# A change to a kernel

A Trainium2 kernel in raw Bass. Each change is traced through the code before it is run; then its result is given, and at the end why.

## The inputs

From the reference program:

~~~python
kernel_name = 'mk_cond_resid_d2_seqx_r4_0cd306'
~~~

The reference program's inputs, by name, type and shape:

~~~text
x: float32 [128, 64, 512]
itok_B_0_7: int32 [128]
fside_8xS_0: float32 [8, 64]
itok_B_0_6: int32 [128]
L0_cond_weights: float32 [8, 64, 64]
L1_cond_W: float32 [512, 512]
L1_cond_A: float32 [8, 16, 512]
L1_cond_Bm: float32 [8, 512, 16]
L1_cond_scalings: float32 [8]
~~~

## The kernel

This version passes the check below. Lines that stand in the diff are not repeated here, as marked.

~~~python
from contextlib import ExitStack
import concourse.bass as bass
from concourse import mybir
F32 = mybir.dt.float32
F32R = mybir.dt.float32r
I32 = mybir.dt.int32
ALU = mybir.AluOpType
ACT = mybir.ActivationFunctionType
AX_X = mybir.AxisListType.X
ds = bass.ds
def cond_residual_layers(nc, x, subject, bias, adapter, w, W, A, Bm, scal, out):
    B, C, T = x.shape
    S = w.shape[0]
    K, R, _ = A.shape
    P = 128
    TC = T // P
    G = 4
    GR = G * R
    assert 2 * C == P and T % P == 0 and T * 4 == 2048 and GR <= 64 and K == S == 8
    PAIRS_MIN = B // 2
    PAIRS = (B + K) // 2
    SLOTS = 2 * PAIRS
# ... lines 23 to 28 stand in the diff
    MID = HEAD + BODY * BODIES
    TAIL = PAIRS - 4
    assert PAIRS_MIN // K == 8 and MID == 52 and TAIL % 4 == 0
    with ExitStack() as ctx:
        def sb(name, shape, dt=F32):
            return ctx.enter_context(nc.sbuf_tensor(name, shape, dt))
        def sem(name):
            return ctx.enter_context(nc.semaphore(name))
# ... lines 37 to 47 stand in the diff
        p_all = sb("p_all", [P, S, C])
        bias_all = sb("bias_all", [P, S, C])
        p_pair = sb("p_pair", [P, XR, P])
        bias_pair = sb("bias_pair", [P, XR, P])
# ... lines 52 to 64 stand in the diff
        ids_i = sb("ids_i", [P, 2], I32)
# ... lines 66 to 77 stand in the diff
        small = sb("small", [P, 4])
        place = sb("place", [P, SLOTS])
        place2 = sb("place2", [P, SLOTS])
        spare = sb("spare", [P, SPARE])
        table = sb("table", [1, PAIRS * 8], I32)
# ... lines 83 to 88 stand in the diff
        bias_in = sem("bias_in")
        bnat_in = sem("bnat_in")
        scal_in = sem("scal_in")
# ... lines 92 to 110 stand in the diff
        m_summed = sem("m_summed")
        m_added = sem("m_added")
        m_hi_ready = sem("m_hi_ready")
        m_ready = sem("m_ready")
        x_in = [sem(f"x_in{i}") for i in range(XR)]
        pair_ready = sem("pair_ready")
        l0_done = sem("l0_done")
        x1_ready = sem("x1_ready")
        x1_hi_ready = sem("x1_hi_ready")
        x1_lo_ready = sem("x1_lo_ready")
        l1_done = sem("l1_done")
        out_ready = sem("out_ready")
        even_out = [sem(f"even_out{i}") for i in range(OR)]
        odd_out = [sem(f"odd_out{i}") for i in range(OR)]
        def at_least(eng, s, v):
            if not isinstance(v, int) or v > 0:
                eng.wait_ge(s, v)
        def pairs(eng, step):
            for j in range(HEAD):
                step(j, j, None)
            with eng.Fori(0, BODIES) as n:
                for u in range(BODY):
                    step(n * BODY + (HEAD + u), (HEAD + u) % 8, n)
            for j in range(MID, MID + 4):
                step(j, j % 8, None)
            with eng.Fori(0, (TAIL - MID - 4) // 4) as q:
                for u in range(4):
                    step(q * 4 + (MID + 4 + u), u, None)
            for j in range(TAIL, PAIRS):
                step(j, j % 8, None)
        def tile_of(j, u, n):
            if u % 2:
                return None
            if n is not None:
                return (n + 1, u // 2) if u >= 4 else (n + 2, u // 2)
            if isinstance(j, int) and j < 7 * 8:
# ... lines 147 to 153 stand in the diff
        @block.sync
        def _(sp):
# ... lines 156 to 206 stand in the diff
        @block.gpsimd
        def _(pool):
            nc.gpsimd.iota(iota_i[:], [[1, SLOTS]], base=0, channel_multiplier=0).then_inc(consts, 1)
            nc.gpsimd.iota(pid_i[:], [[0, 1]], base=0, channel_multiplier=1).then_inc(consts, 1)
            nc.gpsimd.memset(ones[:], 1.0).then_inc(consts, 1)
            nc.gpsimd.memset(ident[:], 0.0).then_inc(consts, 1)
            nc.gpsimd.memset(p_pair[:], 0.0).then_inc(consts, 1)
            pool.wait_ge(consts, 5)
            nc.gpsimd.affine_select(out=before[:], in_=ones[:], compare_op=ALU.is_gt, fill=0.0, base=0,
                                    pattern=[[1, P]], channel_multiplier=-1).then_inc(consts, 1)
            nc.gpsimd.affine_select(out=ident[:], in_=ident[:], compare_op=ALU.not_equal, fill=1.0, base=0,
                                    pattern=[[-1, P]], channel_multiplier=1).then_inc(consts, 1)
            nc.gpsimd.memset(neg[:], 0.0).then_inc(consts, 1)
            pool.wait_ge(consts, 8)
            nc.gpsimd.affine_select(out=neg[:, 0:1], in_=neg[:, 0:1], compare_op=ALU.is_gt, fill=-1.0,
                                    base=2 * R, pattern=[[0, 1]], channel_multiplier=-1).then_inc(consts, 1)
            nc.gpsimd.affine_select(out=neg[:, 1:2], in_=neg[:, 1:2], compare_op=ALU.is_gt, fill=-1.0,
                                    base=R, pattern=[[0, 1]], channel_multiplier=-1).then_inc(consts, 1)
            pool.wait_ge(consts, 10)
            nc.gpsimd.affine_select(out=neg[:, 1:2], in_=neg[:, 1:2], compare_op=ALU.is_gt, fill=0.0,
                                    base=2 * R, pattern=[[0, 1]], channel_multiplier=-1).then_inc(consts, 1)
# ... lines 228 to 247 stand in the diff
                                          .rearrange("p s d -> p (s d)")).then_inc(pair_ready, 1)
                at_least(pool, pair_ready, j * 4)
                place_p(1)
                pool.wait_ge(pair_ready, j * 4 + 1)
                place_p(0)
# ... lines 253 to 350 stand in the diff
                nc.vector.tensor_tensor(x1[:, u % 2], ps[:, u % 2, :].rearrange("p (c n) -> p c n", c=TC),
                                        bias_pair[:, u % XR, :].unsqueeze(1).to_broadcast([P, TC, P]),
                                        ALU.add).then_inc(x1_ready, 1)
            def x1_split(j, u):
# ... lines 355 to 428 stand in the diff
            pe.wait_ge(oh_ready, 1)
# ... lines 430 to 456 stand in the diff
                pe.wait_ge(pair_ready, j * 4 + 4)
                at_least(pe, x1_ready, j - 1)
                for c in range(TC):
# ... lines 460 to 497 stand in the diff
_OUTS = [((128, 64, 512), 'float32')]
def kernel(**inputs):
    import numpy as _np
    import concourse.bacc as _bacc
    from concourse import mybir as _mybir
    from concourse.bass_utils import run_bass_kernel_spmd as _run
    nc = _bacc.Bacc("TRN2", target_bir_lowering=False, num_devices=1)
    arrays, args = {}, []
    for name in _INS:
        a = _np.ascontiguousarray(inputs[name])
        arrays[f"in_{name}_dram"] = a
        args.append(nc.dram_tensor(f"in_{name}_dram", a.shape, _mybir.dt.from_np(a.dtype), kind="ExternalInput").ap())
    for i, (shape, dtype) in enumerate(_OUTS):
        dt = _mybir.dt.from_np(_np.dtype(dtype))
        args.append(nc.dram_tensor(f"out_{i}_dram", shape, dt, kind="ExternalOutput").ap())
    cond_residual_layers(nc, *args)
    r = _run(nc, [arrays], core_ids=[0])
    return r.results[0]["out_0_dram"]
~~~

## The check

Each version is built for the chip and then run in the instruction-level simulator with its race detector on. The run must end, and the outputs must be finite and agree with the reference within bounds. A version can fail by a data race, a semaphore race, a deadlock, NaN or inf, wrong values, a read of memory that it has not written, or a refusal by the build. The simulator fills memory that was never written with NaN and refuses most reads of bytes that still belong to an earlier tile.

## Change 1, to the kernel above

~~~diff
--- before.py
+++ after.py
@@ -23,6 +23,8 @@
     SPARE = SLOTS - B
     XR = 4
     OR = 4
+    AHEAD = 3
+    W_BATCH, W_AHEAD, W_SUBJECT, W_PLACE = 0, 2, 4, 6
     HEAD = 4
     BODY = 8
     BODIES = (PAIRS_MIN - 16) // BODY
@@ -37,11 +39,11 @@
         m_hi = sb("m_hi", [P, K * TC * T], F32R)
         m_lo = sb("m_lo", [P, K * TC * T], F32R)
         wt = sb("wt", [P, TC, T])
-        b_parts = sb("b_parts", [GR, K * T], F32R)
-        b_f = sb("b_f", [GR, 2, T])
+        b_parts = sb("b_parts", [P, T], F32R)
         a_f = sb("a_f", [GR, T])
-        a_parts = sb("a_parts", [GR, T], F32R)
-        b_dup = sb("b_dup", [P, 2, TC, G, R])
+        a_parts = sb("a_parts", [P, T], F32R)
+        b_nat = sb("b_nat", [P, K, TC * R])
+        b_dup = sb("b_dup", [P, TC, P // R, R])
         x_ring = sb("x_ring", [P, XR, T])
         o_ring = sb("o_ring", [P, OR, T])
         w_nat = o_ring
@@ -52,13 +54,12 @@
         x1 = sb("x1", [P, 2, TC, P])
         x1_hi = sb("x1_hi", [P, 2, TC, P], F32R)
         x1_lo = sb("x1_lo", [P, 2, TC, P], F32R)
-        m_f = sb("m_f", [P, T])
-        b_nat = m_f[:].rearrange("p (k c r) -> p k c r", k=K, c=TC)
+        m_f = sb("m_f", [P, 2, T])
         ident = sb("ident", [P, P])
         before = sb("before", [P, P])
         ones = sb("ones", [P, P])
-        scal_all = sb("scal_all", [GR, K])
-        neg = sb("neg", [GR, 2])
+        scal_all = sb("scal_all", [P, K])
+        neg = sb("neg", [P, 2])
         iota_i = sb("iota_i", [P, SLOTS], I32)
         iota = sb("iota", [P, SLOTS])
         pid_i = sb("pid_i", [P, 1], I32)
@@ -66,12 +67,12 @@
         ids = sb("ids", [P, 2])
         vals = sb("vals", [P, 3])
         onehot = sb("onehot", [P, K])
-        cr = sb("cr", [P, 2, K])
         cnt_i = sb("cnt_i", [P, 2, K], I32)
         padded = sb("padded", [P, K])
         key = sb("key", [P, K])
         prec = sb("prec", [P, K, K])
         prec_n = sb("prec_n", [P, K, K])
+        at_place = sb("at_place", [P, K, K])
         start = sb("start", [P, K])
         quant = sb("quant", [P, 4, K])
         quant_b = sb("quant_b", [P, 4])
@@ -83,6 +84,7 @@
         order = sb("order", [1, K], I32)
         order_f = sb("order_f", [1, K])
         ps = ctx.enter_context(nc.psum_tensor("ps", [P, 8, 512], F32))
+        b_turned_at = ps[:, 6, :].rearrange("p (c n) -> p n c", c=TC)
         ids_in = sem("ids_in")
         w_in = sem("w_in")
         w0_in = sem("w0_in")
@@ -92,19 +94,22 @@
         consts = sem("consts")
         p_ready = sem("p_ready")
         dve_step = sem("dve_step")
-        act_step = sem("act_step")
         oh_ready = sem("oh_ready")
         counted = sem("counted")
         place_ready = sem("place_ready")
         tabled = sem("tabled")
-        table_ready = sem("table_ready")
+        order_ready = sem("order_ready")
+        batches_ready = sem("batches_ready")
+        others_ready = sem("others_ready")
         wt_turned = sem("wt_turned")
+        wt_copied = sem("wt_copied")
         wt_ready = sem("wt_ready")
+        b_nat_ready = sem("b_nat_ready")
         b_dupped = sem("b_dupped")
         b_turned = sem("b_turned")
-        b_scaled = sem("b_scaled")
         b_rounded = sem("b_rounded")
         b_ready = sem("b_ready")
+        warmed = sem("warmed")
         a_in = sem("a_in")
         a_rounded = sem("a_rounded")
         a_ready = sem("a_ready")
@@ -147,7 +152,16 @@
                 return 1 + j // 8, u // 2
             return None
         def makes_parts(j, u, n):
-            return n + 2 if n is not None and u == 7 else None
+            if n is None:
+                return 1 if isinstance(j, int) and j == 0 else None
+            return n + 2 if u == 7 else None
+        def turns_b(j, u, n):
+            if n is None:
+                return 1 if isinstance(j, int) and j == 0 else None
+            return n + 2 if u == 5 else None
+        def words(eng, regs, where, most):
+            eng.load(regs, where)
+            return [eng.snap(r, min_val=0, max_val=most) for r in regs]
         def after(j, u, each):
             return j * (each // XR) + (each - each // XR * (u % XR))
         block = ctx.enter_context(nc.Block())
@@ -156,51 +170,39 @@
             with nc.allow_non_contiguous_dma(reason="indices, one per partition"):
                 sp.dma_start(ids_i[:, 0:1], adapter.rearrange("(b a) -> b a", a=1)).then_inc(ids_in, 16)
                 sp.dma_start(ids_i[:, 1:2], subject.rearrange("(b a) -> b a", a=1)).then_inc(ids_in, 16)
-            sp.dma_start(w_nat[:], W.rearrange("(c p) t -> p c t", p=P)).then_inc(w_in, 16)
-            sp.dma_start(m_f[:].rearrange("p (k n) -> p k n", k=K), Bm.rearrange("k (p c) r -> p k (c r)", c=TC)).then_inc(bnat_in, 16)
             for half in range(2):
                 sp.dma_start(p_all[C * half:C * half + C], w.rearrange("s c d -> c s d")).then_inc(w0_in, 16)
-            sp.dma_start(scal_all[:], scal.rearrange("(a k) -> a k", a=1).to_broadcast([GR, K])).then_inc(scal_in, 16)
             sp.dma_start(bias_all[:], bias.rearrange("s d -> (s d)").rearrange("(a n) -> a n", a=1)
                          .to_broadcast([P, S * C]).rearrange("p (s d) -> p s d", s=S)).then_inc(bias_in, 16)
+            regs = [sp.alloc_register(f"sp_word{i}") for i in range(4)]
             def load_a(i):
-                k = sp.value_load(order[0:1, ds(i, 1)], min_val=0, max_val=K - 1)
+                k, = words(sp, regs[:1], order[0:1, ds(i, 1)], K - 1)
                 at_least(sp, a_ready, i)
                 for g in range(G):
                     sp.dma_start(a_f[R * g:R * g + R, :], A[ds(k, 1)].rearrange("k r t -> (k r) t")
                                  ).then_inc(a_in, 16)
-            def batch(j, half):
-                return sp.value_load(table[0:1, ds(j * 8 + half, 1)], min_val=0, max_val=B - 1)
-            def load_x(j, slot):
-                b = [batch(j, half) for half in range(2)]
+            def load_x(j, slot, b):
                 at_least(sp, l0_done, j - XR + 1)
                 for half in range(2):
-                    sp.dma_start(x_ring[C * half:C * half + C, slot, :], x[ds(b[half], 1)].rearrange("b c t -> (b c) t")
-                                 ).then_inc(x_in[slot], 16)
-            def store(b, slot, half, done):
-                sp.dma_start(out[ds(b, 1)].rearrange("b c t -> (b c) t"),
-                             o_ring[C * half:C * half + C, slot, :]).then_inc(done[slot], 16)
-            sp.wait_ge(table_ready, 1)
+                    sp.dma_start(x_ring[C * half:C * half + C, slot, :], x[ds(b[half], 1)]
+                                 .rearrange("b c t -> (b c) t")).then_inc(x_in[slot], 16)
+            sp.wait_ge(order_ready, 1)
             load_a(0)
-            for j in range(XR):
-                load_x(j, j)
+            sp.wait_ge(batches_ready, 1)
+            for j in range(AHEAD):
+                load_x(j, j, words(sp, regs[:2], table[0:1, j * 8:j * 8 + 2], B - 1))
             load_a(1)
             def step(j, u, n):
                 if n is not None and u == HEAD:
                     load_a(n + 2)
-                even = batch(j, 0)
-                odd = batch(j - 1, 1) if not isinstance(j, int) or j > 0 else None
+                more = not isinstance(j, int) or j + AHEAD < PAIRS
+                b = words(sp, regs[:4 if more else 1], table[0:1, ds(j * 8, 4 if more else 1)], B - 1)
                 sp.wait_ge(out_ready, j + 1)
-                store(even, u % OR, 0, even_out)
-                if not isinstance(j, int) or j > 0:
-                    sp.wait_ge(even_out[(u - 1) % OR], after(j - 1, u - 1, 16))
-                    store(odd, (u - 1) % OR, 1, odd_out)
-                if not isinstance(j, int) or j + XR < PAIRS:
-                    load_x(j + XR, u % XR)
+                sp.dma_start(out[ds(b[0], 1)].rearrange("b c t -> (b c) t"),
+                             o_ring[0:C, u % OR, :]).then_inc(even_out[u % OR], 16)
+                if more:
+                    load_x(j + AHEAD, (u + AHEAD) % XR, b[W_AHEAD:W_AHEAD + 2])
             pairs(sp, step)
-            odd = batch(PAIRS - 1, 1)
-            sp.wait_ge(even_out[(PAIRS - 1) % OR], 16 * (PAIRS // OR))
-            store(odd, (PAIRS - 1) % OR, 1, odd_out)
             for slot in range(OR):
                 sp.wait_ge(even_out[slot], 16 * (PAIRS // OR))
                 sp.wait_ge(odd_out[slot], 16 * (PAIRS // OR))
@@ -228,20 +230,36 @@
             pool.wait_ge(consts, 11)
             nc.gpsimd.affine_select(out=neg[:, 1:2], in_=neg[:, 1:2], compare_op=ALU.is_gt, fill=-1.0,
                                     base=3 * R, pattern=[[0, 1]], channel_multiplier=-1).then_inc(consts, 1)
+            nc.gpsimd.memset(b_dup[:], 0.0).then_inc(consts, 1)
+            pool.wait_ge(consts, 13)
+            nc.gpsimd.memset(a_parts[GR:P, :].bitcast(F32), 0.0).then_inc(consts, 1)
+            pool.wait_ge(consts, 14)
             pool.wait_ge(bnat_in, 16)
-            for k in range(K):
-                at_least(pool, b_turned, k - 1)
-                nc.gpsimd.tensor_copy(b_dup[:, k % 2], b_nat[:, k].unsqueeze(2).to_broadcast([P, TC, G, R])
-                                      ).then_inc(b_dupped, 1)
-            pool.wait_ge(b_dupped, K)
+            pool.wait_ge(scal_in, 16)
+            nc.gpsimd.tensor_tensor(b_nat[:], b_nat[:], scal_all[:].unsqueeze(2).to_broadcast([P, K, TC * R]),
+                                    ALU.mult).then_inc(b_nat_ready, 1)
+            pool.wait_ge(b_nat_ready, 1)
+            regs = [pool.alloc_register(f"pool_word{i}") for i in range(2)]
+            def dup_b(i):
+                k, = words(pool, regs[:1], order[0:1, ds(i, 1)], K - 1)
+                at_least(pool, b_turned, i)
+                nc.gpsimd.tensor_copy(b_dup[:, :, 0:G, :], b_nat[:, ds(k, 1), :].rearrange("p k (c r) -> p (k c) r", c=TC)
+                                      .unsqueeze(2).to_broadcast([P, TC, G, R])).then_inc(b_dupped, 1)
+            pool.wait_ge(order_ready, 1)
+            dup_b(0)
+            for c in range(TC):
+                pool.wait_ge(wt_copied, c + 1)
+                nc.gpsimd.tensor_tensor(wt[:, c, c * P:c * P + P], wt[:, c, c * P:c * P + P], ident[:],
+                                        ALU.add).then_inc(wt_ready, 1)
+            pool.wait_ge(wt_ready, TC)
+            pool.wait_ge(b_dupped, 1)
             pool.wait_ge(p_ready, 2)
             pool.wait_ge(bias_in, 16)
-            pool.wait_ge(table_ready, 1)
+            pool.wait_ge(others_ready, 2)
             def step(j, u, n):
                 slot = u % XR
                 at_least(pool, x1_ready, j - XR + 1)
-                s = [pool.value_load(table[0:1, ds(j * 8 + 2 + half, 1)], min_val=0, max_val=S - 1)
-                     for half in range(2)]
+                s = words(pool, regs, table[0:1, ds(j * 8 + W_SUBJECT, 2)], S - 1)
                 def place_p(half):
                     rows = slice(C * half, C * half + C)
                     nc.gpsimd.tensor_copy(p_pair[rows, slot, rows], p_all[rows, ds(s[half], 1), :]
@@ -253,98 +271,106 @@
                 for half in range(2):
                     nc.gpsimd.tensor_copy(bias_pair[:, slot, C * half:C * half + C], bias_all[:, ds(s[half], 1), :]
                                           .rearrange("p s d -> p (s d)")).then_inc(pair_ready, 1)
+                if n is not None and u == HEAD:
+                    dup_b(n + 2)
+                if n is None and isinstance(j, int) and j == 1:
+                    dup_b(1)
             pairs(pool, step)
         @block.vector
         def _(dve):
             steps = [0]
-            def link(ins):
+            def did(ins):
                 steps[0] += 1
                 ins.then_inc(dve_step, 1)
-                dve.wait_ge(dve_step, steps[0])
+                return steps[0]
+            def need(number):
+                dve.wait_ge(dve_step, number)
+            def tt(o, a, b, op):
+                return did(nc.vector.tensor_tensor(o, a, b, op))
+            counts, earlier = ps[:, 0, 0:K], ps[:, 0, K:2 * K]
+            over_k = [P, K, K]
             dve.wait_ge(consts, 2)
+            iota_done = did(nc.vector.tensor_copy(iota[:], iota_i[:]))
             dve.wait_ge(ids_in, 32)
-            nc.vector.tensor_copy(iota[:], iota_i[:]).then_inc(dve_step, 1)
-            nc.vector.tensor_copy(vals[:, 0:1], pid_i[:]).then_inc(dve_step, 1)
-            steps[0] += 2
-            link(nc.vector.tensor_copy(ids[:], ids_i[:]))
-            nc.vector.tensor_copy(vals[:, 1:2], ids[:, 1:2]).then_inc(dve_step, 1)
-            steps[0] += 1
+            need(did(nc.vector.tensor_copy(ids[:], ids_i[:])))
             nc.vector.tensor_scalar(onehot[:], iota[:, 0:K], ids[:, 0:1], None, ALU.is_equal).then_inc(oh_ready, 1)
+            did(nc.vector.tensor_copy(vals[:, 0:1], pid_i[:]))
+            did(nc.vector.tensor_copy(vals[:, 1:2], ids[:, 1:2]))
             dve.wait_ge(counted, 1)
-            link(nc.vector.tensor_copy(cr[:], ps[:, 0, 0:2 * K].rearrange("p (a k) -> p a k", a=2)))
-            link(nc.vector.tensor_copy(cnt_i[:, 0], cr[:, 0, :]))
-            link(nc.vector.tensor_scalar(cnt_i[:, 1], cnt_i[:, 0], 1, None, ALU.bitwise_and))
-            link(nc.vector.tensor_copy(quant[:, 2, :], cnt_i[:, 1]))
-            link(nc.vector.tensor_tensor(padded[:], cr[:, 0, :], quant[:, 2, :], ALU.add))
-            link(nc.vector.scalar_tensor_tensor(out=key[:], in0=padded[:], scalar=float(K), in1=iota[:, 0:K],
-                                                op0=ALU.mult, op1=ALU.subtract))
-            link(nc.vector.tensor_tensor(prec[:], key[:].unsqueeze(1).to_broadcast([P, K, K]),
-                                         key[:].unsqueeze(2).to_broadcast([P, K, K]), ALU.is_gt))
-            link(nc.vector.tensor_tensor(prec_n[:], prec[:], padded[:].unsqueeze(1).to_broadcast([P, K, K]),
-                                         ALU.mult))
-            link(nc.vector.tensor_reduce(start[:], prec_n[:], AX_X, ALU.add))
-            link(nc.vector.tensor_reduce(quant[:, 1, :], prec[:], AX_X, ALU.add))
-            link(nc.vector.tensor_tensor(quant[:, 0, :], start[:], cr[:, 1, :], ALU.add))
-            link(nc.vector.tensor_tensor(quant[:, 3, :], cr[:, 0, :], cr[:, 1, :], ALU.subtract))
-            link(nc.vector.tensor_tensor(prec_n[:], quant[:, 1, :].unsqueeze(1).to_broadcast([P, K, K]),
-                                         iota[:, 0:K].unsqueeze(2).to_broadcast([P, K, K]), ALU.is_equal))
-            link(nc.vector.tensor_tensor(prec_n[:], prec_n[:], iota[:, 0:K].unsqueeze(1).to_broadcast([P, K, K]),
-                                         ALU.mult))
-            link(nc.vector.tensor_reduce(order_f[:], prec_n[0:1], AX_X, ALU.add))
-            link(nc.vector.tensor_copy(order[:], order_f[:]))
-            link(nc.vector.tensor_tensor(quant[:], quant[:], onehot[:].unsqueeze(1).to_broadcast([P, 4, K]),
-                                         ALU.mult))
-            link(nc.vector.tensor_reduce(quant_b[:], quant[:], AX_X, ALU.add))
-            link(nc.vector.tensor_copy(vals[:, 2:3], quant_b[:, 1:2]))
-            link(nc.vector.tensor_scalar(small[:, 0:1], quant_b[:, 0:1], 1.0, None, ALU.add))
-            link(nc.vector.scalar_tensor_tensor(out=small[:, 1:2], in0=quant_b[:, 3:4], scalar=1.0,
-                                                in1=quant_b[:, 2:3], op0=ALU.is_equal, op1=ALU.mult))
-            link(nc.vector.tensor_reduce(small[:, 2:3], padded[:], AX_X, ALU.add))
-            link(nc.vector.tensor_scalar(place[:], iota[:], quant_b[:, 0:1], None, ALU.is_equal))
-            link(nc.vector.tensor_scalar(place2[:], iota[:], small[:, 0:1], small[:, 1:2], ALU.is_equal, ALU.mult))
-            link(nc.vector.tensor_tensor(place[:], place[:], place2[:], ALU.add))
-            link(nc.vector.tensor_scalar(spare[:], iota[:, B:SLOTS], small[:, 2:3], None, ALU.is_ge))
-            link(nc.vector.tensor_tensor(spare[:], spare[:], place[:, 0:SPARE], ALU.mult))
+            key_done = did(nc.vector.scalar_tensor_tensor(out=key[:], in0=counts, scalar=float(K), in1=iota[:, 0:K],
+                                                          op0=ALU.mult, op1=ALU.subtract))
+            cnt_done = did(nc.vector.tensor_copy(cnt_i[:, 0], counts))
+            need(key_done)
+            prec_done = tt(prec[:], key[:].unsqueeze(1).to_broadcast(over_k), key[:].unsqueeze(2).to_broadcast(over_k),
+                           ALU.is_gt)
+            need(cnt_done)
+            odd_done = did(nc.vector.tensor_scalar(cnt_i[:, 1], cnt_i[:, 0], 1, None, ALU.bitwise_and))
+            need(prec_done)
+            place_of_done = did(nc.vector.tensor_reduce(quant[:, 1, :], prec[:], AX_X, ALU.add))
+            need(odd_done)
+            padded_done = tt(padded[:], counts, cnt_i[:, 1], ALU.add)
+            need(place_of_done)
+            at_done = tt(at_place[:], quant[:, 1, :].unsqueeze(1).to_broadcast(over_k),
+                         iota[:, 0:K].unsqueeze(2).to_broadcast(over_k), ALU.is_equal)
+            need(padded_done)
+            prec_n_done = tt(prec_n[:], prec[:], padded[:].unsqueeze(1).to_broadcast(over_k), ALU.mult)
+            need(at_done)
+            at_done = tt(at_place[:], at_place[:], iota[:, 0:K].unsqueeze(1).to_broadcast(over_k), ALU.mult)
+            need(prec_n_done)
+            start_done = did(nc.vector.tensor_reduce(start[:], prec_n[:], AX_X, ALU.add))
+            need(at_done)
+            order_done = did(nc.vector.tensor_reduce(order_f[:], at_place[0:1], AX_X, ALU.add))
+            need(start_done)
+            tt(quant[:, 0, :], start[:], earlier, ALU.add)
+            need(order_done)
+            nc.vector.tensor_copy(order[:], order_f[:]).then_inc(order_ready, 1)
+            did(nc.vector.tensor_copy(quant[:, 2, :], cnt_i[:, 1]))
+            need(did(nc.vector.scalar_tensor_tensor(out=quant[:, 3, :], in0=earlier, scalar=-1.0, in1=cnt_i[:, 0],
+                                                    op0=ALU.mult, op1=ALU.add)))
+            need(tt(quant[:], quant[:], onehot[:].unsqueeze(1).to_broadcast([P, 4, K]), ALU.mult))
+            need(did(nc.vector.tensor_reduce(quant_b[:], quant[:], AX_X, ALU.add)))
+            flag_done = did(nc.vector.scalar_tensor_tensor(out=small[:, 0:1], in0=quant_b[:, 3:4], scalar=1.0,
+                                                           in1=quant_b[:, 2:3], op0=ALU.is_equal, op1=ALU.mult))
+            from_done = did(nc.vector.tensor_scalar(place2[:], iota[:], quant_b[:, 0:1], None, ALU.is_ge))
+            need(flag_done)
+            last_done = tt(small[:, 1:2], small[:, 0:1], quant_b[:, 0:1], ALU.add)
+            total_done = did(nc.vector.tensor_reduce(small[:, 2:3], padded[:], AX_X, ALU.add))
+            did(nc.vector.tensor_copy(vals[:, 2:3], quant_b[:, 1:2]))
+            need(last_done)
+            need(did(nc.vector.scalar_tensor_tensor(out=place[:], in0=iota[:], scalar=small[:, 1:2], in1=place2[:],
+                                                    op0=ALU.is_le, op1=ALU.mult)))
+            need(did(nc.vector.scalar_tensor_tensor(out=spare[:], in0=iota[:, B:SLOTS], scalar=small[:, 2:3],
+                                                    in1=place[:, 0:SPARE], op0=ALU.is_ge, op1=ALU.mult)))
             nc.vector.tensor_tensor(place[:, B:SLOTS], place[:, B:SLOTS], spare[:], ALU.add).then_inc(place_ready, 1)
-            dve.wait_ge(tabled, 1)
-            tab = table[:].rearrange("a (j e) -> a j e", e=8)
-            for m in range(2):
-                nc.vector.tensor_copy(tab[:, :, 2 * m:2 * m + 2], ps[0:1, 1, m * SLOTS:(m + 1) * SLOTS]
-                                      .rearrange("a (j h) -> a j h", h=2)).then_inc(dve_step, 1)
-                steps[0] += 1
-            nc.vector.tensor_copy(tab[:, :, 4:5], ps[0:1, 1, 2 * SLOTS:3 * SLOTS]
-                                  .rearrange("a (j h) -> a j h", h=2)[:, :, 0:1]).then_inc(dve_step, 1)
-            steps[0] += 1
-            dve.wait_ge(dve_step, steps[0])
-            nc.vector.memset(small[:, 3:4], 0.0).then_inc(table_ready, 1)
             dve.wait_ge(w0_in, 32)
             dve.wait_ge(consts, 7)
             for half in range(2):
                 rows = slice(C * half, C * half + C)
                 nc.vector.tensor_tensor(p_all[rows], p_all[rows], ident[rows, rows].unsqueeze(1)
                                         .to_broadcast([C, S, C]), ALU.add).then_inc(p_ready, 1)
-            for c in range(TC):
-                dve.wait_ge(wt_turned, c + 1)
-                link(nc.vector.tensor_copy(wt[:, c, :], ps[:, 4 + c, :]))
-                nc.vector.tensor_tensor(wt[:, c, c * P:c * P + P], wt[:, c, c * P:c * P + P], ident[:],
-                                        ALU.add).then_inc(wt_ready, 1)
+            dve.wait_ge(tabled, 1)
+            rows_of = table[:].rearrange("a (j e) -> a j e", e=8)
+            batches = ps[0:1, 1, 0:SLOTS].rearrange("a (j h) -> a j h", h=2)
+            did(nc.vector.tensor_copy(rows_of[:, :, W_BATCH:W_BATCH + 2], batches))
+            need(did(nc.vector.tensor_copy(rows_of[:, 0:PAIRS - AHEAD, W_AHEAD:W_AHEAD + 2], batches[:, AHEAD:, :])))
+            nc.vector.memset(small[:, 3:4], 0.0).then_inc(batches_ready, 1)
             def a_split(i):
                 dve.wait_ge(a_rounded, i + 1)
-                nc.vector.scalar_tensor_tensor(out=a_parts[:], in0=a_parts[:], scalar=neg[:, 0:1], in1=a_f[:],
+                nc.vector.scalar_tensor_tensor(out=a_parts[0:GR, :], in0=a_parts[0:GR, :], scalar=neg[0:GR, 0:1], in1=a_f[:],
                                                op0=ALU.mult, op1=ALU.add).then_inc(a_ready, 1)
-            def b_split(k):
-                dve.wait_ge(b_rounded, k + 1)
-                cols = b_parts[:, k * T:(k + 1) * T]
-                nc.vector.scalar_tensor_tensor(out=cols, in0=cols, scalar=neg[:, 1:2], in1=b_f[:, k % 2, :],
+            def b_split(i):
+                dve.wait_ge(b_rounded, i + 1)
+                nc.vector.scalar_tensor_tensor(out=b_parts[:], in0=b_parts[:], scalar=neg[:, 1:2], in1=b_turned_at,
                                                op0=ALU.mult, op1=ALU.add).then_inc(b_ready, 1)
             def m_add(t, chunk):
                 dve.wait_ge(m_summed, t + 1)
-                at_least(dve, m_ready, t)
-                nc.vector.tensor_tensor(m_f[:], ps[:, 4 + chunk % 2, :], wt[:, chunk, :], ALU.add).then_inc(m_added, 1)
-            def m_split(t):
+                at_least(dve, m_ready, t - 1)
+                nc.vector.tensor_tensor(m_f[:, chunk % 2], ps[:, 4 + chunk % 2, :], wt[:, chunk, :],
+                                        ALU.add).then_inc(m_added, 1)
+            def m_split(t, chunk):
                 dve.wait_ge(m_hi_ready, t + 1)
                 cols = ds(t * T, T) if not isinstance(t, int) else slice(t * T, t * T + T)
-                nc.vector.tensor_tensor(m_lo[:, cols], m_f[:], m_hi[:, cols], ALU.subtract).then_inc(m_ready, 1)
+                nc.vector.tensor_tensor(m_lo[:, cols], m_f[:, chunk % 2], m_hi[:, cols], ALU.subtract).then_inc(m_ready, 1)
             def x1_add(j, u):
                 dve.wait_ge(l0_done, j + 1)
                 at_least(dve, x1_lo_ready, j - 1)
@@ -355,74 +381,105 @@
                 dve.wait_ge(x1_hi_ready, j + 1)
                 nc.vector.tensor_tensor(x1_lo[:, u % 2], x1[:, u % 2], x1_hi[:, u % 2],
                                         ALU.subtract).then_inc(x1_lo_ready, 1)
-            dve.wait_ge(consts, 12)
-            for k in range(K):
-                b_split(k)
-                if k == 0:
-                    a_split(0)
+            dve.wait_ge(consts, 14)
+            a_split(0)
+            b_split(0)
             dve.wait_ge(wt_ready, TC)
-            for c in range(TC):
-                m_add(c, c)
-                m_split(c)
-            a_split(1)
+            m_add(0, 0)
+            m_add(1, 1)
+            m_split(0, 0)
+            m_add(2, 2)
             x1_add(0, 0)
+            m_split(1, 1)
             x1_split(0, 0)
+            m_add(3, 3)
+            m_split(2, 2)
+            m_split(3, 3)
             def step(j, u, n):
                 if not isinstance(j, int) or j + 1 < PAIRS:
                     x1_add(j + 1, u + 1)
                     x1_split(j + 1, u + 1)
-                if u % 2 and tile_of(j - 1, u - 1, n):
-                    order_at, chunk = tile_of(j - 1, u - 1, n)
-                    m_split(order_at * TC + chunk)
-                if tile_of(j, u, n):
-                    order_at, chunk = tile_of(j, u, n)
-                    m_add(order_at * TC + chunk, chunk)
                 if makes_parts(j, u, n) is not None:
                     a_split(makes_parts(j, u, n))
+                    b_split(makes_parts(j, u, n))
+                if u % 2 and tile_of(j - 1, u - 1, n):
+                    place_at, chunk = tile_of(j - 1, u - 1, n)
+                    m_split(place_at * TC + chunk, chunk)
+                if tile_of(j, u, n):
+                    place_at, chunk = tile_of(j, u, n)
+                    m_add(place_at * TC + chunk, chunk)
             pairs(dve, step)
         @block.scalar
         def _(act):
+            act.dma_start(b_nat[:], Bm.rearrange("k (p c) r -> p k (c r)", c=TC)).then_inc(bnat_in, 16)
+            act.dma_start(scal_all[:], scal.rearrange("(a k) -> a k", a=1).to_broadcast([P, K])).then_inc(scal_in, 16)
+            act.dma_start(w_nat[:], W.rearrange("(c p) t -> p c t", p=P)).then_inc(w_in, 16)
+            reg = act.alloc_register("act_word")
+            act.wait_ge(consts, 3)
+            nc.scalar.activation(x1[:, 0, 0, 0:1], ones[:, 0:1], ACT.Copy).then_inc(warmed, 1)
             def a_round(i):
                 act.wait_ge(a_in, 16 * G + i * (16 * G))
                 at_least(act, m_summed, i * TC)
-                nc.scalar.activation(a_parts[:], a_f[:], ACT.Copy).then_inc(a_rounded, 1)
-            def m_round(t):
+                nc.scalar.activation(a_parts[0:GR, :], a_f[:], ACT.Copy).then_inc(a_rounded, 1)
+            def b_round(i):
+                act.wait_ge(b_turned, i + 1)
+                at_least(act, m_summed, i * TC)
+                nc.scalar.activation(b_parts[:], b_turned_at, ACT.Copy).then_inc(b_rounded, 1)
+            def m_round(t, chunk):
                 act.wait_ge(m_added, t + 1)
                 cols = ds(t * T, T) if not isinstance(t, int) else slice(t * T, t * T + T)
-                nc.scalar.activation(m_hi[:, cols], m_f[:], ACT.Copy).then_inc(m_hi_ready, 1)
+                nc.scalar.activation(m_hi[:, cols], m_f[:, chunk % 2], ACT.Copy).then_inc(m_hi_ready, 1)
             def x1_round(j, u):
                 act.wait_ge(x1_ready, j + 1)
                 at_least(act, l1_done, j - 1)
                 nc.scalar.activation(x1_hi[:, u % 2], x1[:, u % 2], ACT.Copy).then_inc(x1_hi_ready, 1)
-            act.wait_ge(scal_in, 16)
-            for k in range(K):
-                act.wait_ge(b_turned, k + 1)
-                at_least(act, b_ready, k - 1)
-                nc.scalar.activation(b_f[:, k % 2, :].rearrange("p (n c) -> p n c", c=TC),
-                                     ps[0:GR, 2 + k % 2, :].rearrange("p (c n) -> p n c", c=TC), ACT.Copy,
-                                     scale=scal_all[:, k:k + 1]).then_inc(b_scaled, 1)
-                act.wait_ge(b_scaled, k + 1)
-                nc.scalar.activation(b_parts[:, k * T:(k + 1) * T], b_f[:, k % 2, :], ACT.Copy).then_inc(b_rounded, 1)
-                if k == 0:
-                    a_round(0)
-            for c in range(TC):
-                m_round(c)
-            a_round(1)
+            def store_odd(j, u, b):
+                act.wait_ge(even_out[u % OR], after(j, u, 16))
+                act.dma_start(out[ds(b, 1)].rearrange("b c t -> (b c) t"),
+                              o_ring[C:2 * C, u % OR, :]).then_inc(odd_out[u % OR], 16)
+            def copy_wt(c):
+                act.wait_ge(wt_turned, c + 1)
+                nc.scalar.activation(wt[:, c, :], ps[:, 2 + c, :], ACT.Copy).then_inc(wt_copied, 1)
+            copy_wt(0)
+            copy_wt(1)
+            act.wait_ge(tabled, 1)
+            rows_of = table[:].rearrange("a (j e) -> a j e", e=8)
+            nc.scalar.activation(rows_of[:, :, W_SUBJECT:W_SUBJECT + 2], ps[0:1, 1, SLOTS:2 * SLOTS]
+                                 .rearrange("a (j h) -> a j h", h=2), ACT.Copy).then_inc(others_ready, 1)
+            nc.scalar.activation(rows_of[:, :, W_PLACE:W_PLACE + 1], ps[0:1, 1, 2 * SLOTS:3 * SLOTS]
+                                 .rearrange("a (j h) -> a j h", h=2)[:, :, 0:1], ACT.Copy).then_inc(others_ready, 1)
+            copy_wt(2)
+            copy_wt(3)
+            b_round(0)
+            a_round(0)
+            m_round(0, 0)
+            m_round(1, 1)
+            act.wait_ge(warmed, 1)
+            m_round(2, 2)
             x1_round(0, 0)
+            m_round(3, 3)
+            act.wait_ge(batches_ready, 1)
             def step(j, u, n):
+                first = isinstance(j, int) and j == 0
                 if not isinstance(j, int) or j + 1 < PAIRS:
                     x1_round(j + 1, u + 1)
-                act.wait_ge(l1_done, j + 1)
-                slot = u % OR
-                at_least(act, even_out[slot], after(j - OR, u, 16))
-                at_least(act, odd_out[slot], after(j - OR, u, 16))
-                nc.scalar.activation(o_ring[:, slot, :], ps[:, 2 + u % 2, :], ACT.Copy).then_inc(out_ready, 1)
-                if tile_of(j, u, n):
-                    order_at, chunk = tile_of(j, u, n)
-                    m_round(order_at * TC + chunk)
                 if makes_parts(j, u, n) is not None:
                     a_round(makes_parts(j, u, n))
+                    b_round(makes_parts(j, u, n))
+                if not first:
+                    b, = words(act, [reg], table[0:1, ds(j * 8 + (W_BATCH + 1 - 8), 1)], B - 1)
+                act.wait_ge(l1_done, j + 1)
+                at_least(act, even_out[u % OR], after(j - OR, u, 16))
+                at_least(act, odd_out[u % OR], after(j - OR, u, 16))
+                nc.scalar.activation(o_ring[:, u % OR, :], ps[:, 2 + u % 2, :], ACT.Copy).then_inc(out_ready, 1)
+                if tile_of(j, u, n):
+                    place_at, chunk = tile_of(j, u, n)
+                    m_round(place_at * TC + chunk, chunk)
+                if not first:
+                    store_odd(j - 1, u - 1, b)
             pairs(act, step)
+            b, = words(act, [reg], table[0:1, (PAIRS - 1) * 8 + 1:(PAIRS - 1) * 8 + 2], B - 1)
+            store_odd(PAIRS - 1, PAIRS - 1, b)
         @block.tensor
         def _(pe):
             pe.wait_ge(consts, 7)
@@ -430,27 +487,31 @@
             nc.tensor.matmul(ps[:, 0, 0:K], ones[:], onehot[:], start=True, stop=True)
             nc.tensor.matmul(ps[:, 0, K:2 * K], before[:], onehot[:], start=True, stop=True).then_inc(counted, 1)
             pe.wait_ge(w_in, 16)
-            for c in range(TC):
+            def turn_w(c):
                 for o in range(TC):
-                    mm = nc.tensor.transpose(ps[:, 4 + c, o * P:o * P + P], w_nat[:, o, c * P:c * P + P], ident[:])
+                    mm = nc.tensor.transpose(ps[:, 2 + c, o * P:o * P + P], w_nat[:, o, c * P:c * P + P], ident[:])
                 mm.then_inc(wt_turned, 1)
+            def turn_b(i):
+                pe.wait_ge(b_dupped, i + 1)
+                at_least(pe, b_ready, i)
+                for c in range(TC):
+                    mm = nc.tensor.transpose(ps[:, 6, c * P:c * P + P],
+                                             b_dup[:, c].rearrange("p g r -> p (g r)"), ident[:])
+                mm.then_inc(b_turned, 1)
+            turn_w(0)
+            turn_w(1)
             pe.wait_ge(place_ready, 1)
             for m in range(3):
                 mm = nc.tensor.matmul(ps[0:1, 1, m * SLOTS:(m + 1) * SLOTS], vals[:, m:m + 1], place[:],
                                       start=True, stop=True)
             mm.then_inc(tabled, 1)
-            for k in range(K):
-                at_least(pe, b_scaled, k - 1)
-                pe.wait_ge(b_dupped, k + 1)
-                for o in range(TC):
-                    mm = nc.tensor.matmul(ps[0:GR, 2 + k % 2, o * P:o * P + P],
-                                          b_dup[:, k % 2, o].rearrange("p g r -> p (g r)"), ident[:],
-                                          start=True, stop=True)
-                mm.then_inc(b_turned, 1)
-            def m_product(t, chunk, k):
+            turn_w(2)
+            turn_w(3)
+            turn_b(0)
+            def m_product(t, chunk):
                 at_least(pe, m_added, t - 1)
-                nc.tensor.matmul(ps[:, 4 + chunk % 2, :], a_parts[:, chunk * P:chunk * P + P],
-                                 b_parts[:, ds(k * T, T)], start=True, stop=True).then_inc(m_summed, 1)
+                nc.tensor.matmul(ps[:, 4 + chunk % 2, :], a_parts[:, chunk * P:chunk * P + P], b_parts[:],
+                                 start=True, stop=True).then_inc(m_summed, 1)
             def layer0(j, u):
                 slot = u % XR
                 pe.wait_ge(x_in[slot], after(j, u, 32))
@@ -460,38 +521,42 @@
                     mm = nc.tensor.matmul(ps[:, u % 2, c * P:c * P + P], x_ring[:, slot, c * P:c * P + P],
                                           p_pair[:, slot, :], start=True, stop=True)
                 mm.then_inc(l0_done, 1)
-            def layer1(j, u, k):
+            def layer1(j, u, k, tiles_awaited=False):
                 pe.wait_ge(x1_lo_ready, j + 1)
                 at_least(pe, out_ready, j - 1)
                 for c in range(TC):
+                    if tiles_awaited:
+                        pe.wait_ge(m_ready, c + 1)
                     for part, m in ((x1_hi, m_hi), (x1_hi, m_lo), (x1_lo, m_hi)):
                         mm = nc.tensor.matmul(ps[:, 2 + u % 2, :], part[:, u % 2, c, :],
                                               m[:, ds(k * (TC * T) + c * T, T)],
                                               start=(c == 0 and part is x1_hi and m is m_hi),
                                               stop=(c == TC - 1 and part is x1_lo))
                 mm.then_inc(l1_done, 1)
-            pe.wait_ge(table_ready, 1)
-            pe.wait_ge(b_ready, K)
-            pe.wait_ge(wt_ready, TC)
             pe.wait_ge(a_ready, 1)
-            k = pe.value_load(order[0:1, 0:1], min_val=0, max_val=K - 1)
-            for c in range(TC):
-                m_product(c, c, k)
+            pe.wait_ge(b_ready, 1)
+            pe.wait_ge(wt_copied, TC)
+            m_product(0, 0)
+            m_product(1, 1)
             layer0(0, 0)
-            pe.wait_ge(m_ready, TC)
+            m_product(2, 2)
+            m_product(3, 3)
+            pe.wait_ge(others_ready, 2)
+            reg = pe.alloc_register("pe_word")
             def step(j, u, n):
-                k = pe.value_load(table[0:1, ds(j * 8 + 4, 1)], min_val=0, max_val=K - 1)
-                if tile_of(j, u, n):
-                    order_at, chunk = tile_of(j, u, n)
-                    adapter_k = pe.value_load(order[0:1, ds(order_at, 1)], min_val=0, max_val=K - 1)
+                k, = words(pe, [reg], table[0:1, ds(j * 8 + W_PLACE, 1)], K - 1)
                 if not isinstance(j, int) or j + 1 < PAIRS:
                     layer0(j + 1, u + 1)
+                if turns_b(j, u, n) is not None:
+                    turn_b(turns_b(j, u, n))
                 if u == 0 and (n is not None or isinstance(j, int) and 0 < j <= PAIRS_MIN - 8):
                     pe.wait_ge(m_ready, (n + 2) * TC if n is not None else TC * (j // 8 + 1))
-                layer1(j, u, k)
+                layer1(j, u, k, tiles_awaited=isinstance(j, int) and j == 0)
                 if tile_of(j, u, n):
-                    pe.wait_ge(a_ready, order_at + 1)
-                    m_product(order_at * TC + chunk, chunk, adapter_k)
+                    place_at, chunk = tile_of(j, u, n)
+                    pe.wait_ge(a_ready, place_at + 1)
+                    pe.wait_ge(b_ready, place_at + 1)
+                    m_product(place_at * TC + chunk, chunk)
             pairs(pe, step)
 _INS = ['x', 'itok_B_0_7', 'fside_8xS_0', 'itok_B_0_6', 'L0_cond_weights', 'L1_cond_W', 'L1_cond_A', 'L1_cond_Bm',
         'L1_cond_scalings']
~~~

### Trace

1. Hunks in order.
 - Constants: `AHEAD`, `W_*` table columns.
 - SBUF: `b_parts` becomes [P,T], `a_parts` [P,T], `b_f` goes, `b_nat` is separate, `b_dup` is [P,TC,P//R,R], `m_f` has two slots, `scal_all`/`neg` have P rows, `cr` goes, `at_place` is new.
 - PSUM: `b_turned_at` views bank 6.
 - Semaphores: `table_ready` splits into `order_ready`, `batches_ready`, `others_ready`; `wt_copied`, `b_nat_ready`, `warmed` are new.
 - Helpers: `makes_parts` also fires at j=0; `turns_b`, `words`.
 - SP: even stores, x loads three ahead.
 - Pool: zero fills, scaling, `dup_b`, identity into `wt`.
 - DVE: reworked placement, two pairs of batch columns, new M order.
 - ACT: loads, odd stores, W copies, table columns 4 to 6, B rounding.
 - PE: W transposes into banks 2 to 5, `turn_b` into bank 6.

2. Sizes. The old view `p (k c r)` of 512 columns with k=8, c=4 gives R=16, so GR=64 and P//R=8. B=128, K=8 give PAIRS=68, SLOTS=136, SPARE=8, BODIES=6, TAIL=64. `a_parts[GR:P]` therefore starts at partition 64. SBUF shrinks: `b_parts` falls from 16 KiB to 2 KiB and `b_f` (4 KiB) goes, against 2 KiB each for `b_nat` and the `m_f` growth.

3. Padded contraction. Do rows 64..127 contribute garbage? `b_dup` is zeroed before the copies (`pool.wait_ge(consts, 13)`), so the transposed rows are zero. `neg` there is -1, and 0·(-1)+0 is 0. `a_parts` rows 64..127 are zeroed at consts 14, and DVE waits `consts, 14` before `a_split(0)`, whose `a_ready` PE awaits. Closed. Scaling now happens in `b_nat` before the transpose; one scale per adapter commutes with it.

4. B layout and shapes. Transpose c puts b_dup[n,c,·] at column c*128+n; the view `p n c` walks t=4n+c, matching `(p c)` of Bm. `activation(b_parts[:], b_turned_at, ...)` pairs [128,512] with [128,128,4]: 512 elements each, same order. The old code rearranged both sides. Whether the builder insists on equal shapes is not shown; this stays a risk, as does the F32 bitcast zero fill of an F32R operand.

5. Placement. `key` uses raw counts, 8·count−k; padded size is monotone in count, so padded sizes remain non-increasing by place. Place i therefore starts no earlier than pair 8i. `place` is (iota ≥ `quant_b[:, 0:1]`) and (iota ≤ `quant_b[:, 0:1]` + flag), the old two-slot result. The `need` numbers count every earlier `did`: `need(last_done)` covers `place2`, and the later waits cover `total_done` and all three `vals` columns before `place_ready`.

6. Table. Columns 0..3 are DVE's under `batches_ready`; 4..6 are ACT's under `others_ready`=2. SP reads columns 0..3. Last trips: j=64 has j+3=67<68 and reads four words; row 64 column 2 is written since PAIRS−AHEAD=65. At j=65..67 only one word is read. ACT reads column 1 after `batches_ready`; Pool and PE wait `others_ready, 2`. Closed.

7. Bank 1. After `tabled`, DVE reads `batches` and ACT reads columns 136..407 of the same bank and quadrant, with nothing between them. The Trainium skill's PSUM page says two engines reading one bank and quadrant at once collide on silicon, reads included. No byte is written, so as a memory race this is read against read. Whether the simulator models it is not shown. A real hazard, left open. PE first rewrites bank 1 in layer0(1): ACT is ordered by `others_ready`, and DVE by `batches_ready` → SP load → `x_in[1]`.

8. Other banks. W fills 2..5; PE waits `wt_copied, TC` before m_product(0) in bank 4, which also covers layer1 in 2 and 3. Bank 6: `turn_b(i)` waits `b_ready` i, after DVE's read; DVE itself waits `b_rounded`, after ACT's read.

9. Startup order. DVE: m_add 0 and 1, m_split 0, m_add 2 (m_ready 1), x1_add 0, m_split 1, x1_split 0, m_add 3, m_splits 2 and 3. ACT: m_round 0, 1, 2, x1_round 0, m_round 3. PE: products 0 and 1, layer0(0), products 2 (m_added 1) and 3 (m_added 2). x1_split 0 needs ACT only past m_round(2), available after m_add 2. No cycle. Slot t%2 of `m_f` is refilled after m_ready t−1.

10. `warmed`. ACT writes `x1[:,0,0,0:1]` early and DVE's x1_add(0) overwrites it, yet the `warmed` wait stands only before m_round(2). Is it ordered? x1_add(0) follows m_split(0), which waits `m_hi_ready` from a later ACT instruction. The PSUM page calls the ScalarE queue strict FIFO, and the warming write is one column, long before. Small residual doubt about how strictly a detector treats its completion.

11. Step j=0. Pool duplicates B for place 1 in its step 1, after pair 1, needing only b_turned 1. PE: layer0(1), turn_b(1) (b_dupped 2, b_ready 1), layer1(0), then product 4 with a_ready 2, b_ready 2. ACT rounds A and B before its output copy; DVE splits them before m_add(4). SP's load_a(1) needs a_ready 1, from startup. No cycle.

12. Middle, n=0. j=4: load_a(2), dup_b(2) with b_turned 2. j=5: turn_b(2) with b_dupped 3. j=6: product 7. j=7: ACT waits m_summed 8, rounds into `a_parts`/`b_parts`; DVE splits, then m_split(7). j=8: product 8 needs a_ready 3, b_ready 3. Last n=5 makes place 7. Closed.

13. Stores. ACT at step j stores odd j−1 after even_out for j−1; for j=8 that is 28+16−12=32, the second use of slot 3. o_ring refill at j waits both halves of j−4, whose odd DMA was issued at step j−3. Repeated rows at j=64..67 reuse the same slots, so those waits order them. x_ring slot (j+3)%4 waits l0_done ≥ j. Closed.

14. Weighing. No deadlock, stale value or unwritten read follows from the printed lines. The riskiest access is the paired read of bank 1, which changes no data, followed by the shape pairing in `b_round` and the `warmed` write. A pass is likelier than not. The riskiest new write, `b_parts` reuse, is closed by `at_least(act, m_summed, i * TC)`.

Verdict before the run: it passes the check (chance of passing: 66 in 100).

### Result

The version failed with a data race.

~~~text
PsumBankConflict: PSUM bank conflict (core 0): Activation READ(ps) and the earlier DVE READ(ps) both use PSUM bank 1, partitions 0-31, and nothing orders them: the earlier instruction is DVE instruction #34 and engine Activation is only synchronized with DVE instructions through #30.
Prior Instruction I-1950 : DVE TensorCopy out=[dt.int32@table_set+2:[[544, 1], [8, 65], [1, 2]]] in=[dt.float32@ps_set+518:[[4096, 1], [1, 130]]]  update:S[dve_step]++1
Current Instruction I-2261 : ACT Activation wait:S[tabled]>=1 out=[dt.int32@table_set+4:[[544, 1], [8, 68], [1, 2]]] in=[dt.float32@ps_set+648:[[4096, 1], [1, 136]], 0, 1, 0] func=ActivationFunctionType.Copy  update:S[others_ready]++1
~~~

## Trying a fix

Step 7 found this fault and left it open: after `tabled`, the DVE copy of `batches` (I-1950, instruction #34) and the ACT copy of the subject columns (I-2261) read bank 1, partitions 0-31, while ACT knows DVE only through #30. ACT must await `batches_ready`, which follows both DVE reads.

~~~diff
--- before.py
+++ after.py
@@ -444,4 +444,5 @@
             copy_wt(1)
             act.wait_ge(tabled, 1)
+            act.wait_ge(batches_ready, 1)
             rows_of = table[:].rearrange("a (j e) -> a j e", e=8)
             nc.scalar.activation(rows_of[:, :, W_SUBJECT:W_SUBJECT + 2], ps[0:1, 1, SLOTS:2 * SLOTS]
~~~

`need` covers both DVE copies before the memset raises `batches_ready`, so both ACT reads come later. Before that memset DVE waits only for Pool, DMAs and PE's `counted` and `tabled`; none needs ACT past its W load, so no cycle arises. PE's later write to bank 1 follows `others_ready`. What remains is a fault hidden behind this one, chiefly the `warmed` write to `x1`, or the shapes in `b_round`. Chance of passing: 73 in 100.

The patched version failed with a data race.

~~~text
RaceCondition: Serialization hazard (Pool instruction with Q7 core 4 reading SBUF partitions 64-79 then Pool instruction with Q7 core 0 reading SBUF partitions 64-79): the earlier instruction is Pool instruction #34 and engine Pool is only synchronized with Pool instructions through #33 when the current instruction issues; two Q7 cores both reading, or both writing, the same 16 SBUF partitions at the same time can corrupt data and hang the Pool engine (seen on trn2 hardware). Make the Pool engine wait for the earlier instruction's completion before it issues the current one.
Earlier instruction:
I-966 :  PL TensorCopy out=[dt.float32@b_dup_set:[[512, 128], [128, 4], [1, 64]]] in=[dt.float32@b_nat_set:R[Pool_tmp_971][[512, 128], [16, 4], [0, 4], [1, 16]]]  update:S[b_dupped]++1
Current instruction:
[cut]
~~~

### A second try, on top of the first

The bank 1 conflict is gone; another fault that it hid now shows. I-966, Pool #34, is the `dup_b` copy from `b_nat`: it starts at partition 0, so core 4 reads partitions 64-79. The current instruction is cut, but core 0 reading 64-79 fits `place_p(1)`, whose rows start at `C` = 64. `dup_b(0)` is awaited by `pool.wait_ge(b_dupped, 1)`, so the first open copy is likely `dup_b(1)`, added at the end of step 1. Step 2 then waits `pair_ready` 8, which covers the four placement copies, through #33, but not #34, which raises `b_dupped`. The added `dup_b(n + 2)` calls have the same gap. Each needs Pool to await `b_dupped` i + 1; a wait inside `dup_b` covers all.

~~~diff
--- before.py
+++ after.py
@@ -246,4 +246,5 @@
                 nc.gpsimd.tensor_copy(b_dup[:, :, 0:G, :], b_nat[:, ds(k, 1), :].rearrange("p k (c r) -> p (k c) r", c=TC)
                                       .unsqueeze(2).to_broadcast([P, TC, G, R])).then_inc(b_dupped, 1)
+                pool.wait_ge(b_dupped, i + 1)
             pool.wait_ge(order_ready, 1)
             dup_b(0)
~~~

Copy i is the increment numbered i + 1 of `b_dupped`, in the loop too, where i is `n + 2`. The wait therefore ends exactly when that copy has completed, before any `place_p(1)`. It depends on no other engine, so it adds no cycle, and PE's own waits on `b_dupped` keep their counts. The other Pool copies were already awaited. Faults in later steps may still be hidden, such as loop accesses that this run did not reach. Chance of passing: 77 in 100.

The patched version passed the check.

The run confirms both waits in the simulator; the patched version was not run on a chip. It cures both faults: the second patch awaits every `dup_b` copy, `dup_b(n + 2)` included, though no run tested that call alone. The current instruction of the second message is cut, so `place_p(1)` is inferred from the code; the four copies of step 1 that end at #33 are two placement copies and two bias copies, not four placement copies. `batches_ready` gives up the overlap of ACT's table copies and `copy_wt(2)` with DVE's table copies. `dup_b(0)` no longer overlaps the first `wt` addition, which needed no such wait. ACT's later wait for `batches_ready` and Pool's later wait for `b_dupped` 1 are now redundant; SP's wait for `batches_ready` and PE's waits for `b_dupped` 1 and 2 are not.

## Why change 1 failed

The first rule is the Trainium skill's PSUM page's: two engines on one bank and quadrant collide, reads against reads included, so disjoint columns do not help. A wait on a common producer, here PE, orders neither reader against the other. Before the change DVE alone read all three table rows out of bank 1.

A chip is exposed too: the page measured ScalarE and VectorE reads colliding, with error 1004 and wrong data, when they overlap in time. Here nothing keeps the two reads apart once `tabled` is raised; whether they overlap on a chip was not run.

The second rule concerns Pool: the Q7 cores are counted from the operand's start partition, so copies that start at different partitions can put two cores on the same 16 partitions. Program order does not keep them apart; the later one needs a wait on the earlier one's completion. The hazard is real on trn2. Before the change all the copies into `b_dup` came ahead of the steps, closed by `pool.wait_ge(b_dupped, K)`.

The trace in hindsight. Step 7 found the exact pair and rule, then left it open: "No byte is written, so as a memory race this is read against read. Whether the simulator models it is not shown." The page ranks such reads as a fault on the chip, and the result shows that the check counts them as a data race. Step 14 then called it an access that "changes no data", although the page says that colliding readers mostly get wrong data.

Step 7's later ordering for layer0(1) is right: PE waits `others_ready`, and the load behind `x_in[1]` waits `batches_ready`.

Steps 11 and 12 followed `dup_b` for counts and cycles but did not ask which Pool instruction comes next and at which partition it starts. Step 12's "Closed" was wrong there: after `dup_b(2)`, the following step waited for `x1_ready` and `pair_ready`, at counts that do not cover that copy.

The `warmed` doubt in step 10 and the shape doubt in step 4 were no fault here: the patched version keeps both lines and passes.

To carry over. When a change lets two engines access PSUM, check that their accesses are ordered or lie in different banks or quadrants; disjoint columns and read-only access do not exempt them. When it moves a Pool instruction between others, check the start partitions of the Pool instructions around it, and make the later one await the earlier one's completion where different starts put two cores on the same 16 partitions, both reading or both writing.
